# A change to a kernel

A Trainium2 kernel in raw Bass. Each change is traced through the code before it is run; then its result is given, and at the end why.

## The inputs

From the reference program:

~~~python
kernel_name = 'mk_conv_attn_hybrid_d2_conv_nchw512_r4_dbc99f'
~~~

The reference program's inputs, by name, type and shape:

~~~text
x: float32 [16, 128, 28, 28]
L0_conv_dw_w: float32 [128, 1, 3, 3]
L0_conv_dw_b: float32 [128]
L0_conv_bn1_g: float32 [128]
L0_conv_bn1_b: float32 [128]
L0_conv_bn1_m: float32 [128]
L0_conv_bn1_v: float32 [128]
L0_conv_pw_w: float32 [128, 128, 1, 1]
L0_conv_pw_b: float32 [128]
L0_conv_bn2_g: float32 [128]
L0_conv_bn2_b: float32 [128]
L0_conv_bn2_m: float32 [128]
L0_conv_bn2_v: float32 [128]
L1_attn_Wq: float32 [128, 128]
L1_attn_Wk: float32 [128, 128]
L1_attn_Wv: float32 [128, 128]
L1_ffn_Wr: float32 [128, 8]
L1_ffn_W1: float32 [8, 128, 512]
L1_ffn_b1: float32 [8, 512]
L1_ffn_W2: float32 [8, 512, 128]
L1_ffn_b2: float32 [8, 128]
~~~

## The kernel

This version passes the check below. Parts that the changes do not touch are left out, as marked.

~~~python
from contextlib import ExitStack
import concourse.bass as bass
from concourse import mybir
F32 = mybir.dt.float32
F16 = mybir.dt.float16
BF16 = mybir.dt.bfloat16
I32 = mybir.dt.int32
U32 = mybir.dt.uint32
ALU = mybir.AluOpType
ACT = mybir.ActivationFunctionType
AX = mybir.AxisListType
P = 128
IMAGES, SIDE = 16, 28
L = SIDE * SIDE
HALF = L // 2
TOKENS = IMAGES * L
TT, NT = 112, 7
PAD = SIDE + 2
TAPS = 9
PARTS, GROUP_CHANNELS = 4, 32
PLANE = PAD * PAD
EPS = 1e-5
# ... lines 23 to 26 left out
E, HID = 8, 512
FC = HID // P
WSCALE = 64.0
TILE = 256
REGION = TOKENS + TILE
TILES = (2 * TOKENS + E * (TILE - 1)) // TILE
# ... lines 33 to 38 stand in the diff
DEEP = 4
EARLY_IMAGES = 13
# ... lines 41 to 46 stand in the diff
SUM_DEEP, SUM_AHEAD = 4, 2
# ... lines 48 to 50 left out
HELD_AT = (0,)
# ... lines 52 to 58 stand in the diff
FIRST_WEIGHTS = 4
# ... lines 60 to 64 left out
GN = 2 * NT
LOGITS = NT * P
NORMS = 2 * NT + 1
# ... lines 68 to 72 left out
DVE_STEPS = {"x": 4, "norm": 7, "z": 15}
def build(nc, a, out):
    xs16 = nc.dram_tensor("dispatched_rows", (XROWS, ROW), F16, kind="Internal").ap()
    xs = xs16.bitcast(U32)
# ... lines 77 to 80 left out
    with ExitStack() as ctx:
        def sb(name, shape, dt):
            return ctx.enter_context(nc.sbuf_tensor(name, shape, dt))
        def sem(name):
            return ctx.enter_context(nc.semaphore(name))
        psum = [ctx.enter_context(nc.psum_tensor(f"pair_{n}", [P, 2 * BANK], F32)) for n in "abcd"]
        pa, pb, pc, pd = psum
        ident = sb("ident", [P, P], F32)
        ident16 = sb("ident16", [P, P], F16)
        group_avg = sb("group_avg", [P, P], F32)
        before = sb("before", [P, P], BF16)
        table_warm = sb("table_warm", [P, 1], F32)
        ones = sb("ones", [P, P], BF16)
# ... lines 94 to 102 left out
        wr_c = sb("wr_c", [P, E], F32)
# ... lines 104 to 121 left out
        h2 = conv_y[:, pad_words + 2 * L:pad_words + 3 * L]
# ... lines 123 to 130 stand in the diff
        rstd = sb("rstd", [P, NORMS], F32)
        shift = sb("shift", [P, NORMS], F32)
        p1_area = sb("p1_area", [P, FETCHED * 2 * NT * P], F32)
        taken = [0]
        def part(words):
            taken[0] += words
            assert taken[0] <= FETCHED * 2 * NT * P, taken
# ... lines 138 to 144 stand in the diff
        seen_g = sb("seen_g", [P, NT * (L + TT)], BF16)
        seen = seen_g[0:TT, :]
# ... lines 147 to 163 stand in the diff
        over = tbig[:, 1, 0:E * MAXT].rearrange("p (e m) -> p e m", e=E)
# ... lines 165 to 192 left out
        S = {n: sem(n) for n in (
# ... lines 194 to 199 left out
            "q_ready", "k_ready", "v_ready", "sq_ready", "sk_ready", "sv_ready",
# ... lines 201 to 207 stand in the diff
            "dest_ready", "y_ready", "y_copied", "stored_0", "stored_1", "stored_2", "stored_3",
# ... lines 209 to 214 left out
        PAIRS = IMAGES // 2
        def some(value):
            return not (isinstance(value, int) and value <= 0)
# ... lines 218 to 220 left out
            def image(self, d):
                if isinstance(self.k, int) and not 0 <= self.k - d < IMAGES:
                    return None
                if isinstance(self.k, int) and self.held != (d == 4 and self.k - d >= HELD):
                    return None
                return self.k - d, self.j + (self.u - d) // 2, (self.u - d) % 2
# ... lines 227 to 230 left out
        def steps(eng, body, end=STEPS):
            for k in range(LOOP_FROM):
                body(Step(k, k // 2, k % 2))
            with eng.Fori(LOOP_FROM // 2, LOOP_TO // 2) as j:
                body(Step(2 * j, j, 0))
# ... lines 236 to 241 stand in the diff
            if isinstance(t, int):
                count = min(count, TILES - t)
# ... lines 244 to 256 left out
        def _(sp):
# ... lines 258 to 280 left out
            def gate(name, value):
                sp.wait_ge(S[name], value)
                sp.sem_inc(S["plane_gate"], 1)
# ... lines 284 to 302 left out
            def body(step):
# ... lines 304 to 306 left out
                if step.image(3):
                    i, _, u = step.image(3)
                    sp.wait_ge(S["t2_ready"], i + 1)
                    if isinstance(i, int) and i == OVER_FIRST:
                        sp.wait_ge(S["w_lo_ready"], 2 * E)
                    sp.dma_start(t2_all[:, bass.ds(i * L, L)], t2[:, u, :]).then_inc(S[f"t2_kept_{u}"], 16)
                    if not isinstance(i, int) or i + 2 < IMAGES:
                        sp.dma_start(x1[:, u, :], x_img[bass.ds(i + 2, 1)].rearrange("a c l -> c (a l)")).then_inc(S[f"again_{u}"], 16)
                if step.image(0):
                    i, _, u = step.image(0)
# ... lines 317 to 346 left out
            def place_pad(e):
# ... lines 348 to 350 left out
                sp.dma_start(xs[bass.ds(place, TILE), :].rearrange("(s p) c -> p s c", p=P), pad_rows[:, :, :].bitcast(U32)).then_inc(S["padded"], 16)
            y_img = ys.rearrange("(b p r) d -> b p (r d)", b=IMAGES, p=TT)
            def load_y(i):
                if some(i + 1 - ROW_BUFFERS):
                    sp.wait_ge(S["ysum_ready"], i + 1 - ROW_BUFFERS)
# ... lines 356 to 362 stand in the diff
            body(Step(STEPS - 1, (STEPS - 1) // 2, (STEPS - 1) % 2))
            for t in range(AHEAD, TILES):
# ... lines 365 to 372 stand in the diff
                load_tile(t)
# ... lines 374 to 385 left out
        def _(pool):
            G = nc.gpsimd
            done = [0]
            def const(ins):
                done[0] += 1
                ins.then_inc(S["pool_const"], 1)
# ... lines 392 to 414 left out
            const(G.memset(chosen[:], 0.0))
# ... lines 416 to 422 stand in the diff
            const(G.affine_select(out=before[:], in_=before[:], compare_op=ALU.is_gt, fill=0.0, base=0, pattern=[[1, P]], channel_multiplier=-1))
# ... lines 424 to 432 left out
            G.memset(pad_rows[:], 0.0).then_inc(S["pad_ready"], 1)
            pool.wait_ge(S["pad_ready"], 1)
# ... lines 435 to 440 stand in the diff
            rows_end = pool.to_reg(XROWS - 1)
            table_end = pool.to_reg(2 * TOKENS - 1)
            def low_plane(i):
# ... lines 444 to 498 stand in the diff
# ... lines 499 to 501 left out
# ... lines 502 to 510 stand in the diff
                gate("y_copied", t + 1)
                for s in range(2):
                    if s == 1 and t + 3 < TILES:
                        gate("g_ready", 2 * (t + 3) + 2)
                    pool.indirect_dma_start(
                        ys, bass.IndirectOffsetOnAxis(ap=dest[:, place, slot, s:s + 1].bitcast(U32), axis=0),
                        y[:, t % STORE_DEEP, s, :], None, bounds_check=table_end, oob_is_err=False).then_inc(S[f"stored_{place}"], 16)
            for t in range(TILES):
                for i in range(HELD, IMAGES):
# ... lines 520 to 527 stand in the diff
            T = nc.tensor
            pe.wait_ge(S["pool_const"], FIRST_CONSTS)
            def turn_weights():
                pe.wait_ge(S["pool_const"], POOL_CONSTS)
# ... lines 532 to 552 left out
            def gate(name, value):
                pe.wait_ge(S[name], value)
                pe.sem_inc(S["tile_gate"], 1)
# ... lines 556 to 632 left out
            def attend(i):
                pe.wait_ge(S["tri_ready"], i + 1)
                pe.wait_ge(S["sv_ready"], i + 1)
                for h in range(2):
                    tiles = [t for t in range(NT) if t * TT < (h + 1) * HALF]
                    for t in tiles:
                        l0 = max(t * TT, h * HALF)
                        last = T.matmul(pc[:, h * BANK + l0 - h * HALF:h * BANK + HALF], sv[:, t * P:(t + 1) * P],
                                        seen[:, t * L + l0:t * L + (h + 1) * HALF], start=(t == 0), stop=(t == tiles[-1]))
                last.then_inc(S["att_ready"], 1)
            def turn_t2(i, u):
                if isinstance(i, int) and i >= IMAGES - 2:
# ... lines 645 to 664 stand in the diff
# ... lines 665 to 668 left out
                if isinstance(step.k, int) and step.k == 0:
# ... lines 670 to 676 stand in the diff
# ... lines 677 to 708 left out
            def held_t2(i):
                pe.wait_ge(S["h2_ready"], IMAGES)
# ... lines 711 to 721 stand in the diff
            pe.wait_ge(S["rank_read"], HELD)
            pe.wait_ge(S["xn2_ready"], HELD)
# ... lines 724 to 780 left out
        def _(act):
# ... lines 782 to 804 left out
            def first_relu(i):
# ... lines 806 to 810 left out
                A.activation(h1[:, :].rearrange("p (h c) -> p h c", h=2), halves(pa), ACT.Relu,
                             scale=bn[:, 0, 2:3], bias=bn[:, 0, 7:8]).then_inc(S["h1_ready"], 1)
            def second_relu(i):
                if some(i):
                    act.wait_ge(S["x1_ready"], i)
# ... lines 816 to 827 stand in the diff
# ... lines 828 to 830 left out
            def see(i, ts):
                for t in ts:
# ... lines 833 to 836 left out
                    A.activation(seen[:, t * L + t * TT:(t + 1) * L], score_pair(t)[0:TT, 0:L - t * TT], ACT.Sign).then_inc(S["seen_ready"], 1)
            def over_threshold(out_, pair, i, ready, done):
# ... lines 839 to 848 stand in the diff
                A.activation(w1[:, 0, bass.ds(j * HID, HID)], staged[:, 0, j, :], ACT.Copy, scale=WSCALE).then_inc(S["w_hi_ready"], 1)
                A.activation(w2[:, 0, bass.ds(j * HID, HID)], staged[:, 1, j, :], ACT.Copy, scale=WSCALE).then_inc(S["w_hi_ready"], 1)
            def deviations(step):
                act.wait_ge(S["var_ready"], step.k + 1)
                A.activation(root[:, :], var[:, :], ACT.Sqrt).then_inc(S["root_ready"], 1)
            def body(step):
# ... lines 855 to 863 left out
# ... lines 864 to 870 stand in the diff
                if isinstance(step.k, int) and step.k == 0:
# ... lines 872 to 876 left out
# ... lines 877 to 883 stand in the diff
# ... lines 884 to 913 left out
            for t in range(TILES):
                for i in range(HELD, IMAGES):
                    at = HELD_AT[i - HELD]
                    if t == at + 2:
                        deviations(held_step(i))
                    if t == at + 4:
# ... lines 920 to 926 stand in the diff
# ... lines 927 to 937 left out
        def _(dve):
            V = nc.vector
            class Chain:
                def __init__(self, name, base):
                    self.name, self.base, self.n = name, base, 0
                def __call__(self, ins, part=None, image=None):
                    ins.then_inc(S[self.name], 1)
                    self.n += 1
                    if part is not None:
                        group_sums(part, image)
                    dve.wait_ge(S[self.name], self.base + self.n)
            def bc_last(ap, n):
                return ap.rearrange("p (t k) -> p t k", k=1).broadcast_to([ap.shape[0], ap.shape[1], n])
            def bc_mid(ap, n):
                return ap.rearrange("p (k e) -> p k e", k=1).broadcast_to([ap.shape[0], n, ap.shape[1]])
# ... lines 953 to 997 left out
                    V.tensor_tensor(gs[:, 0:4], stats[:, 1], stats[:, 1], ALU.mult).then_inc(S["dve_w"], 1)
# ... lines 999 to 1004 left out
                    V.tensor_reduce(gs[:, 5:6], stats[:, 2], AX.X, ALU.add).then_inc(S["dve_w"], 1)
# ... lines 1006 to 1009 left out
            def group_variance(i):
                dve.wait_ge(S["gmean_ready"], i + 1)
                V.tensor_scalar(gs[:, 14:15], pc[:, 0:1], 0.25, None, ALU.mult)
                V.tensor_scalar(gs[:, 15:16], pc[:, 1:2], 1.0 / L, EPS, ALU.mult, ALU.add)
# ... lines 1014 to 1023 stand in the diff
                if step.image(4):
                    dve.wait_ge(S["stats2_ready"], step.image(4)[0] + 1)
                stats = st[:, :].rearrange("p (t k) -> p k t", k=6)
                V.tensor_tensor(ln[:, 0, :], stats[:, 1], stats[:, 4], ALU.add)
                V.tensor_tensor(ln[:, 2, :], stats[:, 2], stats[:, 5], ALU.add)
# ... lines 1029 to 1035 stand in the diff
                newton(link, var[:, :], root[:, :], newt[:, 0, :], newt[:, 1, :], rstd[:, :])
                if step.image(0):
                    V.tensor_scalar(gs[:, 22:23], rstd[:, GN:GN + 1], WSCALE, None, ALU.mult)
# ... lines 1039 to 1048 stand in the diff
                dve.wait_ge(S["h1_ready"], i + 1)
# ... lines 1050 to 1063 left out
            def spikes(out_, in_, i, threshold, ready, done):
                dve.wait_ge(S[ready], i + 1)
                V.tensor_scalar(out_, in_, threshold, None, ALU.is_ge).then_inc(S[done], 1)
            def hide_later(i):
                if some(NT * i + NT):
                    dve.wait_ge(S["seen_ready"], NT * i + NT)
                diag = seen.rearrange("p (t k) -> p t k", k=L + TT)[:, :, 0:TT]
                V.tensor_tensor(diag, diag, bc_mid(causal[0:TT, :], NT), ALU.mult).then_inc(S["tri_ready"], 1)
            def add_attention(i, j, u):
                if some(16 * j):
                    dve.wait_ge(S[f"t2_kept_{u}"], 16 * j)
                dve.wait_ge(S["att_ready"], i + 1)
                dve.wait_ge(S["x1_ready"], i + 1)
# ... lines 1077 to 1125 stand in the diff
            def low_weights(j):
# ... lines 1127 to 1130 left out
            def body(step):
                norm, cnv, add, att, moe = (step.image(d) for d in range(5))
                following = step.image(-1) if not isinstance(step.k, int) or step.k + 1 < IMAGES else None
                norm_link = Chain("dve_norm", DVE_STEPS["norm"] * step.k)
                if norm:
# ... lines 1136 to 1145 stand in the diff
                    take_logits(moe[0], pd)
# ... lines 1147 to 1280 left out
            def gate(q, half):
                dve.wait_ge(S["tanh_ready"], q + 1)
                V.tensor_scalar(share[:, half, :, :], tanh[:, half, :, :], 0.5 / WSCALE, 0.5 / WSCALE, ALU.mult, ALU.add).then_inc(S["gate_ready"], 1)
# ... lines 1284 to 1295 left out
            for t in range(TILES):
                for i in range(HELD, IMAGES):
                    at, step = HELD_AT[i - HELD], held_step(i)
# ... lines 1299 to 1305 stand in the diff
                        norm_link.n = DVE_STEPS["norm"] - 4
# ... lines 1307 to 1328 left out
            def add_rows(i):
                dve.wait_ge(S["yt_ready"], i + 1)
                if some(16 * (i // SUM_DEEP)):
                    dve.wait_ge(S[f"out_{i % SUM_DEEP}"], 16 * (i // SUM_DEEP))
                V.tensor_tensor(o[:, i % SUM_DEEP, :].rearrange("p (q t) -> p t q", t=NT), psum[i % SUM_DEEP][:, 0:NT * P].rearrange("p (t k) -> p t k", k=P)[:, :, 0:TT],
                                t2_all[:, i * L:(i + 1) * L].rearrange("p (t k) -> p t k", k=TT), ALU.add).then_inc(S["o_ready"], 1)
            dve.wait_ge(S["t2_kept_0"], 16 * PAIRS)
            dve.wait_ge(S["t2_kept_1"], 16 * PAIRS)
            for i in range(SUM_AHEAD):
                sum_rows(i)
            for i in range(IMAGES):
                if i + SUM_AHEAD < IMAGES:
# ... lines 1341 to 1360 left out
~~~

## The check

Each version is built for the chip and then run in the instruction-level simulator with its race detector on. The run must end, and the outputs must be finite and agree with the reference within bounds. A version can fail by a data race, a semaphore race, a deadlock, NaN or inf, wrong values, a read of memory that it has not written, or a refusal by the build. The simulator fills memory that was never written with NaN and refuses most reads of bytes that still belong to an earlier tile.

## Change 1, to the kernel above

~~~diff
--- before.py
+++ after.py
@@ -33,6 +33,9 @@
 LEAST_TILES = 2 * TOKENS // TILE
 XROWS = E * REGION + (TILES - LEAST_TILES + 1) * TILE
 ROW = 2 * P + 6
+FULL = L // P
+REST = L - FULL * P
+REST_AT = {10: (0, 8), 12: (8, 13), 15: (13, 16)}
 SKIP = 1.0e6
 MAXT = TOKENS // TILE + 1
 BANK = 512
@@ -41,6 +44,7 @@
 EARLY = -(-(2 * EARLY_IMAGES * L - E * (TILE - 1)) // TILE)
 LATE = TILES - EARLY
 HELD = IMAGES - 1
+assert REST_AT[EARLY_IMAGES - 1][1] == EARLY_IMAGES and FULL == NT - 1
 AHEAD = 4
 KNOWN = -(-((2 * EARLY_IMAGES * L + E * (TILE - 1)) // TILE + 1) // DEEP) * DEEP
 FETCHED, ROW_BUFFERS = 6, 8
@@ -52,7 +56,7 @@
 LATE_TABLES_AT = 14
 LATE_PARTS = 6
 PADS_AT = 30
-POOL_CONSTS, FIRST_CONSTS = 31, 5
+POOL_CONSTS, FIRST_CONSTS = 30, 5
 W_LOADS = 16
 GELU_HALF = FC // 2
 WEIGHTS_AT = {1: (0, 1, 2, 3), 2: (4, 5), 3: (6, 7)}
@@ -123,8 +127,8 @@
         gs = sb("gs", [P, 32], F32)
         gst = sb("gst", [P, 12], F32)
         pw_masked = sb("pw_masked", [P, P], F32)
-        st = sb("st", [TT, 2 * NT * 6], F32)
-        ln = sb("ln", [TT, 5, 2 * NT], F32)
+        st = sb("st", [P, 2 * NT * 6], F32)
+        ln = sb("ln", [P, 5, 2 * NT], F32)
         var = sb("var", [P, NORMS], F32)
         root = sb("root", [P, NORMS], F32)
         newt = sb("newt", [P, 2, NORMS], F32)
@@ -138,7 +142,7 @@
             return p1_area[:, taken[0] - words:taken[0]]
         xn = part(NT * P)[0:TT, :].rearrange("p (t c) -> p t c", t=NT)
         xt = part(L)
-        xf = part(NT * P)[0:TT, :].rearrange("p (t c) -> p t c", t=NT)
+        xf = part(NT * P).rearrange("p (t c) -> p t c", t=NT)
         sq = part(L // 2).bitcast(BF16)
         sk = part(L // 2).bitcast(BF16)
         sv = part(NT * P // 2)[0:TT, :].bitcast(BF16)
@@ -147,17 +151,19 @@
         t2 = part(2 * L).rearrange("p (u l) -> p u l", u=2)
         t2_all = sb("t2_all", [P, IMAGES * L], F32)
         staged = t2_all[:, IMAGES * L - 2 * E * HID:IMAGES * L].rearrange("p (n e h) -> p n e h", n=2, e=E)
-        rows = part(NT * ROW)[0:TT, :].bitcast(F16).rearrange("p (u t c) -> p u t c", u=2, t=NT)
-        pos = sb("pos", [TT, 2, NT, 2], I32)
-        rt = part(12 * NT * E)[0:TT, :].rearrange("p (k n) -> p k n", k=12)
+        rows = part(NT * ROW).bitcast(F16).rearrange("p (u t c) -> p u t c", u=2, t=NT)
+        pos = sb("pos", [P, 2, NT, 2], I32)
+        rt = part(12 * NT * E).rearrange("p (k n) -> p k n", k=12)
         tap_w = part(TAPS * P // 2).bitcast(F16).rearrange("p (g t c) -> p g t c", g=PARTS, t=TAPS)
         w_raw = part(4 * P).rearrange("p (n c) -> p n c", n=4)
         b2_raw = part(E * P)[0:1, :]
-        rs = sb("rs", [TT, 4, NT], F32)
-        chosen = sb("chosen", [TT, (NT + 1) * E], BF16)
+        rs = sb("rs", [P, 4, NT], F32)
+        chosen = sb("chosen", [P, (NT + 1) * E], BF16)
         base = sb("base", [P, E], F32)
         descend = sb("descend", [P, E], F32)
-        token = sb("token", [TT, NT], F32)
+        token = sb("token", [P, NT], F32)
+        wrapped = sb("wrapped", [P, FULL], F32)
+        rest_image = sb("rest_image", [P, 1], F32)
         tcount = sb("tcount", [P, E, MAXT], F32)
         tsmall = sb("tsmall", [P, 9, E], F32)
         tbig = sb("tbig", [P, 2, max(EARLY, LATE) * E], F32)
@@ -201,7 +207,7 @@
             "score_ready", "seen_ready", "tri_ready", "att_ready", "t2_ready", "t2_kept_0", "t2_kept_1",
             "t2t_ready", "logit_read", "xn2_ready", "hi_ready", "lo_ready", "chosen_ready", "rank_ready", "rank_read",
             "rows_ready", "sent_0", "sent_1", "gates", "staged_0", "staged_1", "staged_2", "staged_3", "w_mean", "w_centred", "b1_loaded_2", "b1_loaded_3", "b1_loaded_4", "w_hi_ready", "w_lo_ready",
-            "dve_w", "dve_x", "dve_norm", "dve_z", "dve_tab", "dve_b",
+            "numbers", "tokens_ready", "dve_w", "dve_x", "dve_norm", "dve_z", "dve_tab", "dve_b",
             "dve_early", "early_kept", "tables_early", "tables_late", "pad_ready", "padded",
             "xrt_loaded_0", "xrt_loaded_1", "xrt_loaded_2", "xrt_loaded_3", "fields_0", "fields_1",
             "h_ready", "g_ready", "g_hi_ready", "ghl_ready", "arg_ready", "tanh_ready", "gate_ready",
@@ -236,6 +242,17 @@
                 body(Step(2 * j + 1, j, 1))
             for k in range(LOOP_TO, end):
                 body(Step(k, k // 2, k % 2))
+        def chunks(i):
+            return FULL + 1 if isinstance(i, int) and i in REST_AT else FULL
+        def height(i, t):
+            return P if t < FULL else REST * (REST_AT[i][1] - REST_AT[i][0])
+        def sent_before(i, j):
+            if not isinstance(i, int):
+                return 32 * FULL * j
+            return 32 * sum(chunks(n) for n in range(i % 2, i, 2))
+        def rest_of(i):
+            a0, a1 = REST_AT[i]
+            return t2_all[:, a0 * L:a1 * L].rearrange("p (n l) -> p n l", n=a1 - a0)[:, :, FULL * P:L]
         def weights_of(step):
             return WEIGHTS_AT.get(step.k, ()) if isinstance(step.k, int) else ()
         def table(engine, entries, t, count, most):
@@ -356,7 +373,7 @@
                 sp.dma_start(rows_of(i).rearrange("p t k d -> p (t k d)"), y_img[i]).then_inc(S[f"yl_loaded_{i % ROW_BUFFERS}"], 16)
             sp.wait_ge(S["tables_early"], 1)
             for u in range(2):
-                sp.wait_ge(S[f"sent_{u}"], 16 * 2 * NT * ((EARLY_IMAGES - u + 1) // 2))
+                sp.wait_ge(S[f"sent_{u}"], sent_before(EARLY_IMAGES + (EARLY_IMAGES - u) % 2, None))
             take_rows(0)
             for t in range(AHEAD):
                 load_tile(t)
@@ -365,8 +382,8 @@
                 if PADS_AT <= t < PADS_AT + E:
                     place_pad(t - PADS_AT)
                 if t == EARLY:
-                    sp.wait_ge(S["sent_0"], 16 * 2 * NT * PAIRS)
-                    sp.wait_ge(S["sent_1"], 16 * 2 * NT * PAIRS)
+                    sp.wait_ge(S["sent_0"], sent_before(IMAGES, None))
+                    sp.wait_ge(S["sent_1"], sent_before(IMAGES + 1, None))
                     sp.wait_ge(S["padded"], 16 * (E + spare))
                 if t % DEEP == 0:
                     take_rows(t)
@@ -416,7 +433,6 @@
             const(G.memset(xf[:], 1.0))
             const(G.iota(base[:], [[REGION, E]], base=0, channel_multiplier=0, allow_small_or_imprecise_dtypes=True))
             const(G.iota(descend[:], [[-1, E]], base=E, channel_multiplier=0, allow_small_or_imprecise_dtypes=True))
-            const(G.iota(token[:], [[1, NT]], base=0, channel_multiplier=NT, allow_small_or_imprecise_dtypes=True))
             settle()
             const(G.affine_select(out=ident[:], in_=ident[:], compare_op=ALU.not_equal, fill=1.0, base=0, pattern=[[-1, P]], channel_multiplier=1))
             const(G.affine_select(out=ident16[:], in_=ident16[:], compare_op=ALU.not_equal, fill=1.0, base=0, pattern=[[-1, P]], channel_multiplier=1))
@@ -435,6 +451,21 @@
             G.memset(pad_rows[:, :, 2 * P:2 * P + 2].bitcast(F32), SKIP).then_inc(S["pad_ready"], 1)
             pool.wait_ge(S["pad_ready"], 2)
             G.memset(pad_rows[:, :, 2 * P + 2:ROW].bitcast(F32), 0.0).then_inc(S["pad_ready"], 1)
+            numbers = [0]
+            def number(ins):
+                numbers[0] += 1
+                ins.then_inc(S["numbers"], 1)
+                pool.wait_ge(S["numbers"], numbers[0])
+            number(G.iota(token[:, 0:FULL], [[NT * REST + 1, FULL]], base=0, channel_multiplier=NT, allow_small_or_imprecise_dtypes=True))
+            number(G.affine_select(out=token[:, 0:FULL], in_=token[:, 0:FULL], compare_op=ALU.is_ge, fill=0.0, base=TT - 1, pattern=[[-REST, FULL]], channel_multiplier=-1))
+            number(G.iota(wrapped[:], [[NT * REST + 1, FULL]], base=1 - L, channel_multiplier=NT, allow_small_or_imprecise_dtypes=True))
+            number(G.affine_select(out=wrapped[:], in_=wrapped[:], compare_op=ALU.is_ge, fill=0.0, base=-TT, pattern=[[REST, FULL]], channel_multiplier=1))
+            number(G.tensor_tensor(token[:, 0:FULL], token[:, 0:FULL], wrapped[:], ALU.add))
+            number(G.iota(token[:, FULL:NT], [[0, 1]], base=NT * (TT - REST) + NT - 1, channel_multiplier=NT, allow_small_or_imprecise_dtypes=True))
+            number(G.memset(rest_image[:], 0.0))
+            for n in range(1, P // REST):
+                number(G.affine_select(out=rest_image[:], in_=rest_image[:], compare_op=ALU.is_ge, fill=float(n * (L - NT * REST)), base=n * REST - 1, pattern=[[0, 1]], channel_multiplier=-1))
+            G.tensor_tensor(token[:, FULL:NT], token[:, FULL:NT], rest_image[:], ALU.add).then_inc(S["tokens_ready"], 1)
             def gate(name, value):
                 pool.wait_ge(S[name], value)
                 pool.sem_inc(S["gates"], 1)
@@ -444,55 +475,53 @@
                 gate("xhi_ready", i + 1)
                 G.tensor_tensor(padx[:, 1, 1:1 + SIDE, 1:1 + SIDE], xn64[:, :].rearrange("p (h w) -> p h w", w=SIDE),
                                 padx[:, 0, 1:1 + SIDE, 1:1 + SIDE], ALU.subtract).then_inc(S["xlo_ready"], 1)
-            def send_row(u, n):
+            def send_row(i, u, n):
                 t, k = n // 2, n % 2
+                m = height(i, t)
                 pool.indirect_dma_start(
-                    xs, bass.IndirectOffsetOnAxis(ap=pos[:, u, t, k:k + 1].bitcast(U32), axis=0),
-                    rows[:, u, t, :].bitcast(U32), None, bounds_check=rows_end, oob_is_err=False).then_inc(S[f"sent_{u}"], 16)
+                    xs, bass.IndirectOffsetOnAxis(ap=pos[0:m, u, t, k:k + 1].bitcast(U32), axis=0),
+                    rows[0:m, u, t, :].bitcast(U32), None, bounds_check=rows_end, oob_is_err=False).then_inc(S[f"sent_{u}"], 16)
             def send_in_step(step, i, u):
                 norm, cnv, add, att, moe = (step.image(d) for d in range(5))
                 rows_whole(i)
-                send_row(u, 0)
+                send_row(i, u, 0)
                 if moe:
                     gate("t2t_ready", moe[0] + 1)
-                send_row(u, 1)
+                send_row(i, u, 1)
                 if att:
                     gate("seen_ready", att[0] * NT + 1)
-                send_row(u, 2)
+                send_row(i, u, 2)
                 if att:
                     gate("seen_ready", att[0] * NT + 3)
-                send_row(u, 3)
-                if att:
-                    gate("seen_ready", att[0] * NT + 5)
-                send_row(u, 4)
+                send_row(i, u, 3)
                 if att:
                     gate("seen_ready", att[0] * NT + NT)
-                send_row(u, 5)
+                send_row(i, u, 4)
                 if add:
                     gate("xn1_ready", add[0] + 1)
-                send_row(u, 6)
+                send_row(i, u, 5)
                 if norm:
                     low_plane(norm[0])
                     gate("xlo_ready", norm[0] + 1)
-                send_row(u, 7)
+                send_row(i, u, 6)
                 if add:
                     gate("xt_ready", add[0] + 1)
-                send_row(u, 8)
+                send_row(i, u, 7)
                 if cnv:
                     gate("h1_ready", cnv[0] + 1)
-                send_row(u, 9)
+                send_row(i, u, 8)
                 if moe:
                     gate("xn2_ready", moe[0] + 1)
-                send_row(u, 10)
-                if moe:
-                    gate("hi_ready", moe[0] + 1)
-                send_row(u, 11)
+                send_row(i, u, 9)
                 if cnv:
                     gate("h2_ready", cnv[0] + 1)
-                send_row(u, 12)
+                send_row(i, u, 10)
                 if add:
                     gate("sk_ready", add[0] + 1)
-                send_row(u, 13)
+                send_row(i, u, 11)
+                if chunks(i) > FULL:
+                    for k in range(2):
+                        send_row(i, u, 2 * FULL + k)
             def body(step):
                 if step.image(5):
                     i, _, u = step.image(5)
@@ -502,9 +531,9 @@
             def rows_whole(i):
                 gate("lo_ready", i + 1)
                 gate("rows_ready", i + 1)
-            def send_rows(u, t):
+            def send_rows(i, u, t):
                 for k in range(2):
-                    send_row(u, 2 * t + k)
+                    send_row(i, u, 2 * t + k)
             steps(pool, body, STEPS + 1)
             def store_tile(t):
                 place, slot = t // DEEP % STORE_BATCHES, t % DEEP
@@ -520,8 +549,8 @@
                     at = HELD_AT[i - HELD] + 8
                     if t == at:
                         rows_whole(i)
-                    if at < t <= at + NT:
-                        send_rows(i % 2, t - at - 1)
+                    if at < t <= at + chunks(i):
+                        send_rows(i, i % 2, t - at - 1)
                 store_tile(t)
         @block.tensor
         def _(pe):
@@ -645,20 +674,28 @@
                     pe.wait_ge(S["xn2_ready"], i)
                 pe.wait_ge(S["h2_ready"], min(i + 3, IMAGES) if isinstance(i, int) else i + 3)
                 pe.wait_ge(S["t2_ready"], i + 1)
-                for t in range(NT):
-                    T.transpose(pd[0:TT, t * P:(t + 1) * P], t2[:, u, t * TT:(t + 1) * TT], ident[:])
-            def logits(u):
-                for t in range(NT):
-                    last = T.matmul(pd[0:TT, LOGITS + t * E:LOGITS + (t + 1) * E], t2[:, u, t * TT:(t + 1) * TT], wr_c[:], start=True, stop=True)
+                for t in range(FULL):
+                    T.transpose(pd[:, t * P:(t + 1) * P], t2[:, u, t * P:(t + 1) * P], ident[:])
+                if chunks(i) > FULL:
+                    turn_rest(i, pd)
+            def turn_rest(i, pair):
+                for n in (0, 1):
+                    pe.wait_ge(S[f"t2_kept_{n}"], 16 * ((REST_AT[i][1] - n + 1) // 2))
+                T.transpose(pair[0:height(i, FULL), FULL * P:NT * P], rest_of(i), ident[:])
+            def logits(i, u, pair):
+                for t in range(FULL):
+                    last = T.matmul(pair[:, LOGITS + t * E:LOGITS + (t + 1) * E], t2[:, u, t * P:(t + 1) * P], wr_c[:], start=True, stop=True)
+                if chunks(i) > FULL:
+                    last = T.matmul(pair[0:height(i, FULL), LOGITS + FULL * E:LOGITS + NT * E], rest_of(i), wr_c[:], start=True, stop=True)
                 last.then_inc(S["t2t_ready"], 1)
             def rank(i, pair):
                 pe.wait_ge(S["chosen_ready"], i + 1)
-                T.matmul(pair[:, 0:(NT + 1) * E], before[0:TT, :], chosen[:, :], start=True, stop=False)
-                for t in range(NT):
-                    n_after = NT - t
-                    last = T.matmul(pair[:, (t + 1) * E:(NT + 1) * E].rearrange("p (t e) -> p t e", e=E), ones[0:TT, :],
-                                    chosen[:, t * E:(t + 1) * E].rearrange("p (k e) -> p k e", k=1).broadcast_to([TT, n_after, E]),
-                                    start=False, stop=(t == NT - 1))
+                count = chunks(i)
+                T.matmul(pair[:, 0:(count + 1) * E], before[:, :], chosen[:, 0:(count + 1) * E], start=True, stop=False)
+                for t in range(count):
+                    last = T.matmul(pair[:, 0:(t + 1) * E].rearrange("p (t e) -> p t e", e=E), ones[:, :],
+                                    chosen[:, (t + 1) * E:(t + 2) * E].rearrange("p (k e) -> p k e", k=1).broadcast_to([P, t + 1, E]),
+                                    start=False, stop=(t == count - 1))
                 last.then_inc(S["rank_ready"], 1)
             def body(step):
                 norm, cnv, add, att, moe = (step.image(d) for d in range(5))
@@ -670,7 +707,7 @@
                     turn_weights()
                 if moe:
                     turn_t2(moe[0], moe[2])
-                    logits(moe[2])
+                    logits(moe[0], moe[2], pd)
                 if att:
                     scores(step, att[0], (0, 1))
                 if add:
@@ -711,11 +748,10 @@
                 pe.wait_ge(S["rank_read"], i)
                 pe.wait_ge(S["xn2_ready"], i)
                 pe.wait_ge(S["t2_ready"], i + 1)
-                for t in range(NT):
-                    T.transpose(pa[0:TT, t * P:(t + 1) * P], t2[:, i % 2, t * TT:(t + 1) * TT], ident[:])
-                for t in range(NT):
-                    last = T.matmul(pa[0:TT, LOGITS + t * E:LOGITS + (t + 1) * E], t2[:, i % 2, t * TT:(t + 1) * TT], wr_c[:], start=True, stop=True)
-                last.then_inc(S["t2t_ready"], 1)
+                for t in range(FULL):
+                    T.transpose(pa[:, t * P:(t + 1) * P], t2[:, i % 2, t * P:(t + 1) * P], ident[:])
+                turn_rest(i, pa)
+                logits(i, i % 2, pa)
             pe.wait_ge(S["tables_early"], 1)
             pe.wait_ge(S["b2_moved"], 32)
             pe.wait_ge(S["w_lo_ready"], 2 * E)
@@ -816,12 +852,18 @@
                 act.wait_ge(S["pw_ready"], i + 1)
                 A.activation(h2[:, :].rearrange("p (h c) -> p h c", h=2), halves(pd), ACT.Relu,
                              scale=bn[:, 1, 6:7], bias=bn[:, 1, 7:8]).then_inc(S["h2_ready"], 1)
-            def norm_rows(out_, pair, n0, ts, done, width=P):
+            def norm_first(ts):
                 for t in ts:
-                    last = A.activation(out_[:, t, 0:width], pair[0:TT, t * P:t * P + width], ACT.Identity,
-                                        scale=rstd[0:TT, n0 + t:n0 + t + 1], bias=shift[0:TT, n0 + t:n0 + t + 1])
-                if NT - 1 in ts:
-                    last.then_inc(S[done], 1)
+                    last = A.activation(xn[:, t, :], pb[0:TT, t * P:(t + 1) * P], ACT.Identity,
+                                        scale=rstd[0:TT, t:t + 1], bias=shift[0:TT, t:t + 1])
+                last.then_inc(S["xn1_ready"], 1)
+            def norm_second(i, pair, ts):
+                for t in ts:
+                    m = height(i, t)
+                    last = A.activation(xf[0:m, t, 0:P - 1], pair[0:m, t * P:t * P + P - 1], ACT.Identity,
+                                        scale=rstd[0:m, NT + t:NT + t + 1], bias=shift[0:m, NT + t:NT + t + 1])
+                if chunks(i) - 1 in ts:
+                    last.then_inc(S["xn2_ready"], 1)
             def copy_xt(i):
                 if some(i):
                     act.wait_ge(S["v_ready"], i)
@@ -839,10 +881,10 @@
                 act.wait_ge(S[ready], i + 1)
                 A.activation(out_, pair[:, 0:L], ACT.Relu, bias=below_qk[:, 0:1]).then_inc(S[done], 1)
             def high_rows(i, j, u):
-                if some(16 * 2 * NT * j):
-                    act.wait_ge(S[f"sent_{u}"], 16 * 2 * NT * j)
+                if some(sent_before(i, j)):
+                    act.wait_ge(S[f"sent_{u}"], sent_before(i, j))
                 act.wait_ge(S["xn2_ready"], i + 1)
-                A.activation(rows[:, u, :, 0:P], xf[:, :, :], ACT.Identity).then_inc(S["hi_ready"], 1)
+                A.activation(rows[:, u, 0:chunks(i), 0:P], xf[:, 0:chunks(i), :], ACT.Identity).then_inc(S["hi_ready"], 1)
             def high_weights(j):
                 act.wait_ge(S["w_centred"], j + 1)
                 act.wait_ge(S[f"b1_loaded_{HIGH_OF[j]}"], 16 * len(HIGH_AT[HIGH_OF[j]]))
@@ -864,7 +906,7 @@
                 if add:
                     if some(add[0]):
                         act.wait_ge(S["xnt_ready"], add[0])
-                    norm_rows(xn, pb, 0, range(NT), "xn1_ready")
+                    norm_first(range(NT))
                 if norm:
                     normalise(norm[0], norm[2])
                     high_plane(norm[0])
@@ -877,7 +919,7 @@
                 if moe:
                     if some(moe[0]):
                         act.wait_ge(S["lo_ready"], moe[0])
-                    norm_rows(xf, pd, NT, range(NT), "xn2_ready", P - 1)
+                    norm_second(moe[0], pd, range(chunks(moe[0])))
                     high_rows(*moe)
                 for n in HIGH_AT.get(step.k, ()) if isinstance(step.k, int) else ():
                     high_weights(n)
@@ -920,7 +962,7 @@
                         act.wait_ge(S["norm_ready"], i + 5)
                         act.wait_ge(S["lo_ready"], i)
                     if at + 4 <= t < at + 8:
-                        norm_rows(xf, pa, NT, range(2 * (t - at - 4), min(2 * (t - at - 3), NT)), "xn2_ready", P - 1)
+                        norm_second(i, pa, range(2 * (t - at - 4), min(2 * (t - at - 3), chunks(i))))
                     if t == at + 8:
                         high_rows(i, i // 2, i % 2)
                 if t + 2 < TILES:
@@ -1014,10 +1056,15 @@
                 V.tensor_scalar(gs[:, 16:17], pc[:, 0:1], -0.25, None, ALU.mult).then_inc(S["gvar_ready"], 1)
                 dve.wait_ge(S["gvar_ready"], i + 1)
                 V.scalar_tensor_tensor(out=var[:, GN:GN + 1], in0=gs[:, 14:15], scalar=gs[:, 16:17], in1=gs[:, 15:16], op0=ALU.mult, op1=ALU.add)
-            def token_stats(pair, n0, done):
+            def first_stats(pair):
                 for t in range(NT):
-                    last = V.bn_stats(st[:, 6 * (n0 + t):6 * (n0 + t) + 6], pair[0:TT, t * P:(t + 1) * P])
-                last.then_inc(S[done], 1)
+                    last = V.bn_stats(st[0:TT, 6 * t:6 * t + 6], pair[0:TT, t * P:(t + 1) * P])
+                last.then_inc(S["stats1_ready"], 1)
+            def second_stats(i, pair):
+                for t in range(chunks(i)):
+                    m = height(i, t)
+                    last = V.bn_stats(st[0:m, 6 * (NT + t):6 * (NT + t) + 6], pair[0:m, t * P:(t + 1) * P])
+                last.then_inc(S["stats2_ready"], 1)
             def variances(link, step):
                 if step.image(2):
                     dve.wait_ge(S["stats1_ready"], step.image(2)[0] + 1)
@@ -1029,7 +1076,7 @@
                 link(V.tensor_tensor(ln[:, 1, :], stats[:, 1], stats[:, 4], ALU.subtract))
                 link(V.tensor_tensor(ln[:, 3, :], ln[:, 1, :], ln[:, 1, :], ALU.mult))
                 link(V.scalar_tensor_tensor(out=ln[:, 4, :], in0=ln[:, 3, :], scalar=P / 4.0, in1=ln[:, 2, :], op0=ALU.mult, op1=ALU.add))
-                V.tensor_scalar(var[0:TT, 0:GN], ln[:, 4, :], 1.0 / P, EPS, ALU.mult, ALU.add).then_inc(S["var_ready"], 1)
+                V.tensor_scalar(var[:, 0:GN], ln[:, 4, :], 1.0 / P, EPS, ALU.mult, ALU.add).then_inc(S["var_ready"], 1)
             def scales(link, step, pair):
                 dve.wait_ge(S["root_ready"], step.k + 1)
                 dve.wait_ge(S["var_ready"], step.k + 1)
@@ -1039,10 +1086,15 @@
                     V.scalar_tensor_tensor(out=shift[:, GN:GN + 1], in0=gs[:, 16:17], scalar=WSCALE, in1=rstd[:, GN:GN + 1],
                                            op0=ALU.mult, op1=ALU.mult)
                 if step.image(4):
-                    last_channel = pair[0:TT, 0:NT * P].rearrange("p (t c) -> p c t", c=P)[:, P - 1, :]
-                    V.scalar_tensor_tensor(out=shift[0:TT, NT:GN], in0=last_channel, scalar=-1.0, in1=rstd[0:TT, NT:GN],
+                    last_channel = pair[:, 0:NT * P].rearrange("p (t c) -> p c t", c=P)[:, P - 1, :]
+                    V.scalar_tensor_tensor(out=shift[:, NT:NT + FULL], in0=last_channel[:, 0:FULL], scalar=-1.0, in1=rstd[:, NT:NT + FULL],
                                            op0=ALU.mult, op1=ALU.mult)
-                V.scalar_tensor_tensor(out=shift[0:TT, 0:NT], in0=ln[:, 0, 0:NT], scalar=-0.5, in1=rstd[0:TT, 0:NT],
+                    i = step.image(4)[0]
+                    if chunks(i) > FULL:
+                        m = height(i, FULL)
+                        V.scalar_tensor_tensor(out=shift[0:m, NT + FULL:GN], in0=last_channel[0:m, FULL:NT], scalar=-1.0, in1=rstd[0:m, NT + FULL:GN],
+                                               op0=ALU.mult, op1=ALU.mult)
+                V.scalar_tensor_tensor(out=shift[0:TT, 0:NT], in0=ln[0:TT, 0, 0:NT], scalar=-0.5, in1=rstd[0:TT, 0:NT],
                                        op0=ALU.mult, op1=ALU.mult).then_inc(S["norm_ready"], 1)
             def mask_weights(i):
                 link = Chain("dve_x", DVE_STEPS["x"] * i)
@@ -1077,49 +1129,62 @@
                 V.tensor_tensor(t2[:, u, :].rearrange("p (t h q) -> p t h q", t=NT, h=2),
                                 pc[:, :].rearrange("p (h c) -> p h c", h=2)[:, :, 0:HALF].rearrange("p h (q t) -> p t h q", t=NT),
                                 x1[:, u, :].rearrange("p (h q t) -> p t h q", h=2, t=NT), ALU.add).then_inc(S["t2_ready"], 1)
-            def rt3(k):
-                return rt[:, k, :].rearrange("p (t e) -> p t e", e=E)
-            def pick(link, values, best, out_mask, parts, image):
-                link(V.tensor_reduce(rs[:, best, :], rt3(values), AX.X, ALU.max), parts[0], image)
-                link(V.tensor_tensor(rt3(1), rt3(values), bc_last(rs[:, best, :], E), ALU.is_equal), parts[1], image)
-                link(V.tensor_tensor(rt3(2), rt3(1), bc_mid(descend[0:TT, :], NT), ALU.mult), parts[2], image)
-                link(V.tensor_reduce(rs[:, 3, :], rt3(2), AX.X, ALU.max), parts[3], image)
-                link(V.tensor_tensor(rt3(out_mask), rt3(2), bc_last(rs[:, 3, :], E), ALU.is_equal), parts[4], image)
+            def rt3(k, count):
+                return rt[:, k, 0:count * E].rearrange("p (t e) -> p t e", e=E)
+            def pick(link, values, best, out_mask, count, parts, image):
+                link(V.tensor_reduce(rs[:, best, 0:count], rt3(values, count), AX.X, ALU.max), parts[0], image)
+                link(V.tensor_tensor(rt3(1, count), rt3(values, count), bc_last(rs[:, best, 0:count], E), ALU.is_equal), parts[1], image)
+                link(V.tensor_tensor(rt3(2, count), rt3(1, count), bc_mid(descend[:, :], count), ALU.mult), parts[2], image)
+                link(V.tensor_reduce(rs[:, 3, 0:count], rt3(2, count), AX.X, ALU.max), parts[3], image)
+                link(V.tensor_tensor(rt3(out_mask, count), rt3(2, count), bc_last(rs[:, 3, 0:count], E), ALU.is_equal), parts[4], image)
             def take_logits(i, pair):
-                V.tensor_copy(rt[:, 10, :], pair[0:TT, LOGITS:LOGITS + NT * E]).then_inc(S["logit_read"], 1)
+                if chunks(i) > FULL:
+                    m = height(i, FULL)
+                    V.tensor_copy(rt[0:m, 10, FULL * E:NT * E], pair[0:m, LOGITS + FULL * E:LOGITS + NT * E])
+                V.tensor_copy(rt[:, 10, 0:FULL * E], pair[:, LOGITS:LOGITS + FULL * E]).then_inc(S["logit_read"], 1)
             def route(i, j, u, following, att):
-                link = Chain("dve_z", DVE_STEPS["z"] * i)
+                link, count = Chain("dve_z", DVE_STEPS["z"] * i), chunks(i)
+                if isinstance(i, int) and i == 0:
+                    dve.wait_ge(S["tokens_ready"], 1)
+                if count > FULL and height(i, FULL) < P:
+                    V.memset(chosen[:, NT * E:(NT + 1) * E], 0.0)
                 dve.wait_ge(S["logit_read"], i + 1)
                 dve.wait_ge(S["norm_ready"], i + 5)
-                link(V.tensor_tensor(rt3(0), rt3(10), bc_last(rstd[0:TT, NT:2 * NT], E), ALU.mult), 0, following)
-                pick(link, 0, 0, 4, (1, 2, 3, 4, 5), following)
-                link(V.scalar_tensor_tensor(out=rt[:, 5, :], in0=rt[:, 4, :], scalar=-3.0e38, in1=rt[:, 0, :], op0=ALU.mult, op1=ALU.add), 6, following)
+                link(V.tensor_tensor(rt3(0, count), rt3(10, count), bc_last(rstd[:, NT:NT + count], E), ALU.mult), 0, following)
+                pick(link, 0, 0, 4, count, (1, 2, 3, 4, 5), following)
+                link(V.scalar_tensor_tensor(out=rt[:, 5, 0:count * E], in0=rt[:, 4, 0:count * E], scalar=-3.0e38, in1=rt[:, 0, 0:count * E], op0=ALU.mult, op1=ALU.add), 6, following)
                 if att:
                     add_attention(*att)
-                pick(link, 5, 2, 6, (None,) * 5, None)
-                V.tensor_tensor(chosen[:, 0:NT * E], rt[:, 4, :], rt[:, 6, :], ALU.add).then_inc(S["chosen_ready"], 1)
-                if some(16 * 2 * NT * j):
-                    dve.wait_ge(S[f"sent_{u}"], 16 * 2 * NT * j)
-                fields = rows[:, u, :, 2 * P:ROW].bitcast(F32)
-                V.tensor_scalar(fields[:, :, 0], token[:, :], 2.0, None, ALU.mult)
-                V.tensor_scalar(fields[:, :, 1], rs[:, 3, :], -1.0, float(E), ALU.mult, ALU.add)
-                V.tensor_tensor(fields[:, :, 2], rs[:, 2, :], rs[:, 0, :], ALU.subtract)
-                link(V.tensor_scalar(token[:, :], token[:, :], float(L), None, ALU.add))
+                pick(link, 5, 2, 6, count, (None,) * 5, None)
+                if count > FULL:
+                    m = height(i, FULL)
+                    V.tensor_tensor(chosen[0:m, NT * E:(NT + 1) * E], rt[0:m, 4, FULL * E:NT * E], rt[0:m, 6, FULL * E:NT * E], ALU.add)
+                V.tensor_tensor(chosen[:, E:NT * E], rt[:, 4, 0:FULL * E], rt[:, 6, 0:FULL * E], ALU.add).then_inc(S["chosen_ready"], 1)
+                if some(sent_before(i, j)):
+                    dve.wait_ge(S[f"sent_{u}"], sent_before(i, j))
+                fields = rows[:, u, 0:count, 2 * P:ROW].bitcast(F32)
+                V.tensor_scalar(fields[:, :, 0], token[:, 0:count], 2.0, None, ALU.mult)
+                V.tensor_scalar(fields[:, :, 1], rs[:, 3, 0:count], -1.0, float(E), ALU.mult, ALU.add)
+                V.tensor_tensor(fields[:, :, 2], rs[:, 2, 0:count], rs[:, 0, 0:count], ALU.subtract)
+                if count > FULL:
+                    V.tensor_scalar(token[:, FULL:NT], token[:, FULL:NT], float(L * (REST_AT[i][1] - REST_AT[i][0])), None, ALU.add)
+                link(V.tensor_scalar(token[:, 0:FULL], token[:, 0:FULL], float(L), None, ALU.add))
                 return link
             def place(link, i, u, pair):
+                count = chunks(i)
                 dve.wait_ge(S["rank_ready"], i + 1)
-                link(V.tensor_tensor(rt3(7), pair[0:TT, 0:NT * E].rearrange("p (t e) -> p t e", e=E), bc_mid(base[0:TT, :], NT), ALU.add))
-                V.tensor_tensor(base[:, :], base[:, :], pair[:, NT * E:(NT + 1) * E], ALU.add).then_inc(S["rank_read"], 1)
+                link(V.tensor_tensor(rt3(7, count), pair[:, E:(count + 1) * E].rearrange("p (t e) -> p t e", e=E), bc_mid(base[:, :], count), ALU.add))
+                V.tensor_tensor(base[:, :], base[:, :], pair[:, 0:E], ALU.add).then_inc(S["rank_read"], 1)
                 dve.wait_ge(S["rank_read"], i + 1)
-                V.tensor_tensor(rt3(8), rt3(4), rt3(7), ALU.mult)
-                link(V.tensor_tensor(rt3(9), rt3(6), rt3(7), ALU.mult))
+                V.tensor_tensor(rt3(8, count), rt3(4, count), rt3(7, count), ALU.mult)
+                link(V.tensor_tensor(rt3(9, count), rt3(6, count), rt3(7, count), ALU.mult))
                 with nc.allow_low_precision(reason="one whole number below 2**24 and zeros in each sum"):
-                    V.tensor_reduce(pos[:, u, :, 0], rt3(8), AX.X, ALU.add)
-                    V.tensor_reduce(pos[:, u, :, 1], rt3(9), AX.X, ALU.add).then_inc(S["rows_ready"], 1)
+                    V.tensor_reduce(pos[:, u, 0:count, 0], rt3(8, count), AX.X, ALU.add)
+                    V.tensor_reduce(pos[:, u, 0:count, 1], rt3(9, count), AX.X, ALU.add).then_inc(S["rows_ready"], 1)
                 assert link.n == DVE_STEPS["z"], link.n
             def low_rows(i, u):
                 dve.wait_ge(S["hi_ready"], i + 1)
-                V.tensor_tensor(rows[:, u, :, P:2 * P], xf[:, :, :], rows[:, u, :, 0:P], ALU.subtract).then_inc(S["lo_ready"], 1)
+                V.tensor_tensor(rows[:, u, 0:chunks(i), P:2 * P], xf[:, 0:chunks(i), :], rows[:, u, 0:chunks(i), 0:P], ALU.subtract).then_inc(S["lo_ready"], 1)
             def centre_weights(j):
                 dve.wait_ge(S["w_mean"], j + 1)
                 V.tensor_tensor(staged[0:P - 1, 0, j, :], staged[0:P - 1, 0, j, :], mean_place(j)[0:P - 1, :], ALU.subtract).then_inc(S["w_centred"], 1)
@@ -1136,10 +1201,10 @@
                     group_variance(norm[0])
                 if moe:
                     dve.wait_ge(S["t2t_ready"], moe[0] + 1)
-                    token_stats(pd, NT, "stats2_ready")
+                    second_stats(moe[0], pd)
                 if add:
                     dve.wait_ge(S["t1_ready"], add[0] + 1)
-                    token_stats(pb, 0, "stats1_ready")
+                    first_stats(pb)
                 if step.normed():
                     variances(norm_link, step)
                 if moe:
@@ -1299,7 +1364,7 @@
                     norm_link = Chain("dve_norm", DVE_STEPS["norm"] * (i + 4))
                     if t == at + 1:
                         dve.wait_ge(S["t2t_ready"], i + 1)
-                        token_stats(pa, NT, "stats2_ready")
+                        second_stats(i, pa)
                         take_logits(i, pa)
                         variances(norm_link, step)
                     if t == at + 3:
~~~

### Trace

1. Hunks in order.
 - Constants: FULL=784//128=6, REST=16, REST_AT, two asserts, POOL_CONSTS 31→30.
 - Buffers: `st`, `ln`, `xf`, `rows`, `pos`, `rt`, `rs`, `chosen`, `token` grow from 112 to 128 partitions. `wrapped` and `rest_image` are new, as are semaphores `numbers` and `tokens_ready`.
 - Helpers: `chunks`, `height`, `sent_before`, `rest_of`.
 - SP: `sent_0/1` wait values.
 - Pool: token numbers by iota/select; row sends with 12 or 14 DMAs per image.
 - PE: transposes and logits in 128-column chunks, `turn_rest`, and `rank` with its blocks reversed.
 - ACT: `norm_first`, `norm_second`, `high_rows`.
 - DVE: stats, variances, scales, routing, place, `low_rows`.

2. Partition of tokens. Every image sends columns 0..767 itself. Columns 768..783 go with image 10 (images 0-7, height 128), image 12 (8-12, height 80) and image 15 (13-15, height 48). Early images hold 13·768+13·16 = 13·784 tokens, so the EARLY arithmetic still counts all of them.

3. Can image 10 be reached with a symbolic index, so that `chunks` returns 6? LOOP_TO is left out. The range test in `image` applies only to integer k, and DVE's `following` takes image(-1) for every symbolic k. So k+1 must be below 16, and with even loop bounds LOOP_TO is at most 14. Image 10 is routed at k=14, unrolled. Likewise image(5) on Pool requires the loop to start at 6 or later, so i=0 at k=4 is an integer and the `tokens_ready` wait is emitted. This closes on the printed lines, given that the loop bodies must be valid.

4. Token numbers. The old column c is t'·112+p' with number 7p'+t'. For c=128t+p, c=112t+(16t+p). With 16t+p<112 the number is 7p+113t, matching step `NT * REST + 1`. Otherwise it is 7p+113t+1-784, matching base `1 - L`. The selects keep 111-16t-p≥0 and -112+16t+p≥0, which are complementary, and the sum is right. At t=5, p=127: 16t+p=207, p'=95, so one wrap is enough. Rest: column 768+r has p'=96+r, t'=6, number 7(96+r)+6. Partition 16n+r gives 112n extra and `rest_image` adds 672n, so 784n. Increments 784·8 and 784·5 move it to images 8 and 13. Correct.

5. Pool ordering of those. Each `number` waits for its own completion, as the Trainium skill's GPSIMD page requires where one core's output feeds another. The last add increments `tokens_ready`, and DVE waits for it before its first use. The removed `const` matches 31→30.

6. `rank`. Block 0 of `chosen` is zero from `memset(chosen[:])` and is never written later, because writes start at E. `before` gives block t+1 the in-chunk prefix. `ones` times chunk t then adds to blocks 0..t. Chunk c sits in block c+1 and receives chunks c+1 onward; block 0 receives all of them. `place` reads blocks from E and adds block 0 to `base`. Ranks are unique and the total is right; the chunk order is reversed, but each row carries its token number. start=True is only on the first matmul, which covers all blocks used, so the PSUM bits are set for the adds.

7. Stale rest partitions. Image 12 fills 80 of 128. Does `chosen` keep image 10's rows 80..127? `V.memset(chosen[:, NT * E:(NT + 1) * E], 0.0)` clears them first, followed by linked waits, then the write of 0:m. PE's rank(11) read is finished because place(11) waited for `rank_ready`. Image 15 takes the same branch. `rt` plane 10, `xf` and the rest columns of `rstd` hold image 10's finite values in all 128 partitions, and sends are cut to m. For u=1, the first use of rows/pos chunk 6 is image 15, where `high_rows`, `low_rows`, the fields and `pos` all write 128 partitions.

8. Unwritten reads in partitions 112..127: `variances` reads `st[:, ...]` in all partitions, while `first_stats` writes 0:TT. Before the change `st`'s second half was already read at k=2,3 before any moe image, so it needs an initialisation, which lies in the left-out constants. If that is spelled `st[:]`, the taller buffer is covered; those lines are not printed. `xf` is printed as `memset(xf[:], 1.0)`, which covers 128. `var` was already [P, NORMS] and ACT reads it whole. `ones` on 112..127 also rests on an unseen memset. This stays a small risk.

9. `t2_kept` waits. Image 10: 64 and 64. Image 12: 112 (images 0,2,..,12) and 96. Image 15: 128 and 128. Could partial increments of two DMAs mix? `add_attention(i)` waits for 16·j on that parity before t2 is rewritten, and SP stores only after `t2_ready`, so one parity's stores never overlap. For image 12, SP issues the store at k=15 and PE waits at k=16. For image 15, SP issues in its last body after four tile loads; its printed `sent` waits before that count the sends of images ≤12 only. No cycle shows. The `staged` overlay in `t2_all` is guarded by `w_lo_ready`, waited for at OVER_FIRST.

10. `sent` counts. For the loop, 192·j with j=i//2, all earlier images having six chunks. Early u=0: sent_before(14)=32·(42+2)=1408; u=1: sent_before(13)=1152. At the end: 1600 and 1568. Pool issues 12 DMAs of 16 per image, 14 for 10 and 12, and for 15 seven tiles of two. Every count matches. Dropped gates (`hi_ready`, the middle `seen_ready`) only paced the issue; `rows_whole` still waits for `lo_ready`, which follows `hi_ready`.

11. DVE links: 1+5+1+5+1 in `route`, 2 in `place`: 15, as asserted. `norm` keeps its count. In the held ACT part, ranges (0,2),(2,4),(4,6),(6,7) cover seven chunks, and chunk 6 carries `xn2_ready`.

12. Operands. `rest_of(i)` is [128, n, 16] with step 784 between runs, used as stationary/transpose input with 128, 80 or 48 columns. Partitions come from dim 0, as the Trainium skill's SBUF page demands, and later dims are element steps. Output is [m,128] at words 768..895, inside bank 1; logits are at 944..951, same bank. Whether the builder's transpose accepts a three-dimensional input is not decided by the printed lines. Three-dimensional APs already serve as moving and output operands in `rank`.

13. PSUM reads of the rest chunk (`bn_stats`, `last_channel[0:m]`, `norm_second`, `take_logits`) all stop at m, which the transpose and logits wrote. `take_logits` and the `chosen` writes put the increment on the later DVE instruction, with DVE a FIFO queue.

14. Weighing: token arithmetic, ranks, counts and waits all close. The riskiest new access is PE's read of `rest_of(i)` in `t2_all`, closed by the `t2_kept_n` waits in `turn_rest`. Remaining doubts are the builder's view of the 3-D transpose operand and the unseen memsets of `st` and `ones`. The forecast is a pass.

Verdict before the run: it passes the check (chance of passing: 79 in 100).

### Result

The version was refused by the build.

~~~text
AssertionError: matmul: the stationary operand (lhsT) lowers to [[12544, 128], [784, 8], [1, 16]], which must be a [K, M] pattern with exactly one free dimension (got 3 dims including the partition dim); slice or rearrange lhsT so its free dims merge (the compiler back end: "RHS AP can only have one free dimension")
  line 244, in steps: body(Step(k, k // 2, k % 2))
  line 709, in body: turn_t2(moe[0], moe[2])
  line 680, in turn_t2: turn_rest(i, pd)
  line 684, in turn_rest: T.transpose(pair[0:height(i, FULL), FULL * P:NT * P], rest_of(i), ident[:])
~~~

## Trying a fix

The build refuses `turn_rest(10, pd)`: the stationary operand lowers to `[[12544, 128], [784, 8], [1, 16]]`. Here 12544 is the row length of `t2_all` (16 images of 784), 128 its partitions, 784 the step between eight images, and 16 is `REST`. `rest_of(i)` skips 768 columns between runs, so its free dimensions cannot merge. Step 12 of the trace left this acceptance undecided. `logits` passes the same operand as stationary in its rest matmul, for images 10, 12 and 15. A repair can supply the gathered columns contiguously before PE reads them, and then has to order both accesses. Planes 7 to 9 of `rt` hold 168 words and are dead from the previous image's `place` until this image's, so they need no new space. DVE copies there after the `t2_kept_n` waits; PE waits for that copy.

~~~diff
--- before.py
+++ after.py
@@ -208,5 +208,5 @@
             "t2t_ready", "logit_read", "xn2_ready", "hi_ready", "lo_ready", "chosen_ready", "rank_ready", "rank_read",
             "rows_ready", "sent_0", "sent_1", "gates", "staged_0", "staged_1", "staged_2", "staged_3", "w_mean", "w_centred", "b1_loaded_2", "b1_loaded_3", "b1_loaded_4", "w_hi_ready", "w_lo_ready",
-            "numbers", "tokens_ready", "dve_w", "dve_x", "dve_norm", "dve_z", "dve_tab", "dve_b",
+            "numbers", "tokens_ready", "rest_ready", "dve_w", "dve_x", "dve_norm", "dve_z", "dve_tab", "dve_b",
             "dve_early", "early_kept", "tables_early", "tables_late", "pad_ready", "padded",
             "xrt_loaded_0", "xrt_loaded_1", "xrt_loaded_2", "xrt_loaded_3", "fields_0", "fields_1",
@@ -254,4 +254,6 @@
             a0, a1 = REST_AT[i]
             return t2_all[:, a0 * L:a1 * L].rearrange("p (n l) -> p n l", n=a1 - a0)[:, :, FULL * P:L]
+        def rest_columns(i):
+            return rt[:, 7:10, :].rearrange("p k n -> p (k n)")[:, 0:height(i, FULL)]
         def weights_of(step):
             return WEIGHTS_AT.get(step.k, ()) if isinstance(step.k, int) else ()
@@ -680,12 +682,11 @@
                     turn_rest(i, pd)
             def turn_rest(i, pair):
-                for n in (0, 1):
-                    pe.wait_ge(S[f"t2_kept_{n}"], 16 * ((REST_AT[i][1] - n + 1) // 2))
-                T.transpose(pair[0:height(i, FULL), FULL * P:NT * P], rest_of(i), ident[:])
+                pe.wait_ge(S["rest_ready"], sorted(REST_AT).index(i) + 1)
+                T.transpose(pair[0:height(i, FULL), FULL * P:NT * P], rest_columns(i), ident[:])
             def logits(i, u, pair):
                 for t in range(FULL):
                     last = T.matmul(pair[:, LOGITS + t * E:LOGITS + (t + 1) * E], t2[:, u, t * P:(t + 1) * P], wr_c[:], start=True, stop=True)
                 if chunks(i) > FULL:
-                    last = T.matmul(pair[0:height(i, FULL), LOGITS + FULL * E:LOGITS + NT * E], rest_of(i), wr_c[:], start=True, stop=True)
+                    last = T.matmul(pair[0:height(i, FULL), LOGITS + FULL * E:LOGITS + NT * E], rest_columns(i), wr_c[:], start=True, stop=True)
                 last.then_inc(S["t2t_ready"], 1)
             def rank(i, pair):
@@ -1130,4 +1131,9 @@
                                 pc[:, :].rearrange("p (h c) -> p h c", h=2)[:, :, 0:HALF].rearrange("p h (q t) -> p t h q", t=NT),
                                 x1[:, u, :].rearrange("p (h q t) -> p t h q", h=2, t=NT), ALU.add).then_inc(S["t2_ready"], 1)
+            def gather_rest(i):
+                dve.wait_ge(S["rows_ready"], i)
+                for n in (0, 1):
+                    dve.wait_ge(S[f"t2_kept_{n}"], 16 * ((REST_AT[i][1] - n + 1) // 2))
+                V.tensor_copy(rest_columns(i).rearrange("p (n r) -> p n r", r=REST), rest_of(i)).then_inc(S["rest_ready"], 1)
             def rt3(k, count):
                 return rt[:, k, 0:count * E].rearrange("p (t e) -> p t e", e=E)
@@ -1198,4 +1204,6 @@
                 following = step.image(-1) if not isinstance(step.k, int) or step.k + 1 < IMAGES else None
                 norm_link = Chain("dve_norm", DVE_STEPS["norm"] * step.k)
+                if moe and chunks(moe[0]) > FULL:
+                    gather_rest(moe[0])
                 if norm:
                     group_variance(norm[0])
@@ -1363,4 +1371,6 @@
                     at, step = HELD_AT[i - HELD], held_step(i)
                     norm_link = Chain("dve_norm", DVE_STEPS["norm"] * (i + 4))
+                    if t == at:
+                        gather_rest(i)
                     if t == at + 1:
                         dve.wait_ge(S["t2t_ready"], i + 1)
~~~

Both stationary uses become one contiguous run of 128, 80 or 48 columns. The copy stands before DVE's waits on PE in the step, and `place` overwrites planes 7 to 9 only after `t2t_ready`. The sums stay unchanged and no buffer is added. Risks are left-out ordering around the last SP store and held image 15, unseen constant memsets in partitions 112 to 127, and a second fault in code that the refused build never reached. Chance of passing: 66 in 100.

The patched version failed with a data race.

~~~text
RaceCondition: Single-core race (core 0)
WRITE(token) without proper synchronization with prior op READ(token) which is DVE instruction #962, but this WRITE is only synchronized with DVE instructions through #959.
Prior Instruction I-21715 : DVE TensorScalarPtr wait:S[sent_0]>=960 out=[dt.float32@p1_area_set+5504:[[10752, 128], [131, 7]]] in=[dt.float32@token_set:[[7, 128], [1, 7]], 2] op0=AluOpType.mult reverse0=False op1=AluOpType.bypass reverse1=False apply_transpose=False is_tensor_scalar_addr=False is_scalar_tensor_tensor=False is_tensor_tensor_scan=False negate_second_output=False 
[cut]
~~~

### A second try, on top of the first

The first fault is gone: the build accepts the gathered operand, and the run reached image 10. A race that the refusal hid now shows. The prior op is `fields[:, :, 0]` from `token[:, 0:count]`: its `sent_0` wait of 960 is 192 times 5, so the image is 10 and u is 0, and it reads seven columns. The message is cut before the writing instruction. After #962 come two more field instructions, then the change's write of `token[:, FULL:NT]`, which starts six columns into that read; DVE is known complete only through #959. Images 0 to 9 write exactly the six columns read, and passed. The rest write and the following write of `token[:, 0:FULL]` both differ from the seven-column read. A repair can put a completion wait before both. A semaphore of its own leaves the 15 links intact; other printed rest writes on DVE already follow waits.

~~~diff
--- before.py
+++ after.py
@@ -208,5 +208,5 @@
             "t2t_ready", "logit_read", "xn2_ready", "hi_ready", "lo_ready", "chosen_ready", "rank_ready", "rank_read",
             "rows_ready", "sent_0", "sent_1", "gates", "staged_0", "staged_1", "staged_2", "staged_3", "w_mean", "w_centred", "b1_loaded_2", "b1_loaded_3", "b1_loaded_4", "w_hi_ready", "w_lo_ready",
-            "numbers", "tokens_ready", "rest_ready", "dve_w", "dve_x", "dve_norm", "dve_z", "dve_tab", "dve_b",
+            "numbers", "tokens_ready", "rest_ready", "token_read", "dve_w", "dve_x", "dve_norm", "dve_z", "dve_tab", "dve_b",
             "dve_early", "early_kept", "tables_early", "tables_late", "pad_ready", "padded",
             "xrt_loaded_0", "xrt_loaded_1", "xrt_loaded_2", "xrt_loaded_3", "fields_0", "fields_1",
@@ -1172,6 +1172,8 @@
                 V.tensor_scalar(fields[:, :, 0], token[:, 0:count], 2.0, None, ALU.mult)
                 V.tensor_scalar(fields[:, :, 1], rs[:, 3, 0:count], -1.0, float(E), ALU.mult, ALU.add)
-                V.tensor_tensor(fields[:, :, 2], rs[:, 2, 0:count], rs[:, 0, 0:count], ALU.subtract)
+                last = V.tensor_tensor(fields[:, :, 2], rs[:, 2, 0:count], rs[:, 0, 0:count], ALU.subtract)
                 if count > FULL:
+                    last.then_inc(S["token_read"], 1)
+                    dve.wait_ge(S["token_read"], sorted(REST_AT).index(i) + 1)
                     V.tensor_scalar(token[:, FULL:NT], token[:, FULL:NT], float(L * (REST_AT[i][1] - REST_AT[i][0])), None, ALU.add)
                 link(V.tensor_scalar(token[:, 0:FULL], token[:, 0:FULL], float(L), None, ALU.add))
~~~

The third field instruction completes after the read of `token` in DVE's queue, so its increment orders both writes behind #962. The counts are 1, 2 and 3 for images 10, 12 and 15, incremented and waited for by DVE alone, so no cycle arises. What remains is later code not yet run: `rank` with seven chunks, the copies for images 12 and 15, and the held path, with left-out lines around them. Chance of passing: 70 in 100.

The patched version passed the check.

The run confirms that both faults are gone in the simulator; the patched version was not run on a chip. The copy and its waits cure the operand, and `token_read` orders both writes of `token` behind the read. The message is cut before it names the write, and no run ordered only one of the two, so it is not shown that a repair has to order both. The `rows_ready` wait was not tested alone either.

## Why change 1 failed

Two rules decide. The stationary operand may have one free dimension; the build's message states it. The Trainium skill's TensorE page gives a transpose as `in.T @ identity`, so the input of `T.transpose` is that operand. Two free dims merge only where the outer step equals the inner count times the inner step, and 784 is not 16 times 1. Before the change, printed stationary operands such as `t2[:, u, t * TT:(t + 1) * TT]` had one free dim.

The second fault is a write after a read on one engine. The race detector asks for a completion wait or an explicit drain, even in DVE's one queue, where a write overlaps an earlier read: its message reports this for `token` at image 10, while images 0 to 9, whose update itself reads and overwrites in place exactly the columns read, passed. Before the change, the read and the write both took `token[:, :]`, the same seven columns, with no wait between them. The change kept that spacing for image 10 but split the write in two, against a read that covers both parts.

On a chip. The build refuses this version, so no program exists and nothing reaches a chip.

The trace in hindsight. Step 12 came to the deciding operand and did not decide it. It formed the pattern, "[128, n, 16] with step 784 between runs, used as stationary/transpose input", and left it open, leaning on "Three-dimensional APs already serve as moving and output operands in `rank`". In the printed code the stationary operands `before`, `ones`, `sv[:, t * P:(t + 1) * P]` and the `t2` slices all have one free dim; in `rank` only the broadcast moving operand and the rearranged output have more. That asymmetry marked `rest_of(i)` as the one new kind of operand.

Step 14 then named the waits as what closes this access; they order it but say nothing of its legality. Its sentence that "token arithmetic, ranks, counts and waits all close" is false as to the waits, and its forecast of a pass is false. Step 1 is slightly off: the diff adds one assert line with two conditions.

The trace named no second fault. Step 11 counted the DVE links without asking what each write of `token` follows. The read of `token[:, 0:count]` has no link of its own, and the rest write comes three instructions later. The recounted `sent` values in step 10 (1408, 1152, 1600, 1568) and the `t2_kept` values in step 9 hold.

To carry over. When a change feeds a sliced and rearranged view to a transpose or as lhsT, write out its [step, count] pairs and check that the free dims merge into one; a multi-dimensional moving or output operand elsewhere does not show that the stationary one may have that shape. When it splits an in-place update, compare each new write with the earlier reads that it overlaps. Unless the write itself reads and overwrites in place exactly the elements of that read, look for a completion wait or an explicit drain between them, even on one engine.
